# Blockwise cross-attention, then a top-1 expert feed-forward layer with ternary weights

A Trainium2 kernel in raw Bass, and a series of changes to it. Each change is traced through the code, then its result is given.

The first loop runs over 256-token chunks, with attention in tiles of 128 tokens. PE projects, scores and attends, DVE takes maxima, divides and routes tokens to experts, ACT takes exponentials and copies PSUM results to SBUF, and SP and GpSimd move data. Work of several chunks overlaps in each body, and the PSUM banks `A`, `ST`, `AV`, `M0`, `M1` and `M2` are shared among stages by counting semaphores such as `max_done`, `e_done` and `negmaxT_ready`. Beside the chunks, nine feed-forward weight blocks are made ternary: ACT takes absolute values and signs, PE sums the absolute values, and DVE's `thresholds` and `quantise` turn the sums and signs into `t1` and `t2`, the last three blocks being summed inside the loop. A second loop then runs the expert layers over row tiles once `weights_done` has reached `BLOCKS`.

## The inputs

The reference program's inputs, by name, type and shape:

~~~text
x: float32 [64, 64, 128]
ctx_1024: float32 [64, 64, 128]
L0_xattn_Wq: float32 [128, 128]
L0_xattn_bq: float32 [128]
L0_xattn_Wk: float32 [128, 128]
L0_xattn_bk: float32 [128]
L0_xattn_Wv: float32 [128, 128]
L0_xattn_bv: float32 [128]
L0_xattn_Wo: float32 [128, 128]
L0_xattn_bo: float32 [128]
L0_ffn_shared_w1: float32 [256, 128]
L0_ffn_shared_w2: float32 [128, 256]
L0_ffn_expert_w1: float32 [8, 256, 128]
L0_ffn_expert_w2: float32 [8, 128, 256]
L0_ffn_router_w: float32 [8, 128]
L0_ffn_ln_gamma: float32 [128]
L0_ffn_ln_beta: float32 [128]
~~~

## The kernel

This version passes the check below. Parts that the changes do not touch are left out, as marked.

~~~python
from contextlib import ExitStack
import concourse.bass as bass
from concourse import mybir
ALU = mybir.AluOpType
ACT = mybir.ActivationFunctionType
X = mybir.AxisListType.X
F32 = mybir.dt.float32
F16 = mybir.dt.float16
BF16 = mybir.dt.bfloat16
I32 = mybir.dt.int32
P = 128
D = 128
S = 64
HEADS, HD = 16, 8
QUADS = HEADS // 4
TILE = 128
CH = 256
NB = CH // S
EXPERTS = 8
FE = 256
BLOCKS = EXPERTS + 1
LN_EPS = 1e-5
VW = HD + 1
LNE = 4.1588830833596715
ROW = 2 * D + 4
GATE, TOKEN = 2 * D, 2 * D + 1
def block_program(nc, x_in, ctx_in, wts_in, ffn_in, out):
    TOKENS = out.shape[0]
    NCH = TOKENS // CH
    NT = TOKENS // TILE
    SLOTS = -(-((TOKENS + EXPERTS * (TILE - 1)) // TILE) // 8) * 8
    STEPS = SLOTS // 2
    ROWBUFS = 6
    assert (STEPS - 8) % ROWBUFS == 0
    NOWHERE = float(2 * TOKENS)
    SCALE = float(HD) ** -0.5
    WB = 6
    SLOTS3 = 3
    qk_dram = nc.dram_tensor("qk_terms", (SLOTS3, 2, 4, 4, 32, CH), F16).ap()
    by_expert = nc.dram_tensor("rows_by_expert", (EXPERTS * TOKENS, ROW), F32).ap()
    with ExitStack() as stack:
        def sb(name, shape, dt=F32):
            return stack.enter_context(nc.sbuf_tensor(name, shape, dt))
        def sem(name):
            return stack.enter_context(nc.semaphore(name))
# ... lines 46 to 149 left out
        banks = [stack.enter_context(nc.psum_tensor(f"bank{i}", [P, 512], F32)) for i in range(8)]
        A = banks[0:2]
        ST = banks[2:4]
        AV = banks[4]
        M0, M1, M2 = banks[5:8]
        XT = (banks[0], banks[7])
        F1 = ((banks[1], banks[2]), (banks[3], banks[4]))
        YY = (banks[5], banks[6])
# ... lines 158 to 237 left out
        LATE = NCH + 2
        LATER = {3: 6, 4: 7, 5: 8}
        def chunks(eng, body):
            for c in range(LATE):
                body(c, c % 2, c)
        def twos(c, r, shift):
            return (c + (shift + 2 - (r + shift) % 2)) * 8
        def uses(c):
            return (c // SLOTS3 + 1) * 16
        def carry_waits(eng):
            eng.sem_inc(carried, 1)
        def v_sums(hp):
            return M1[64 * hp:64 * hp + 64, 0:CH].rearrange("p (x d) -> p x d", d=HD)
        def v_part(r, hp, lo=0, hi=HD):
            return v_t[64 * hp:64 * hp + 64, r].rearrange("p b pr hp d -> p hp (b pr) d")[:, hp, :, lo:hi]
        def has(j):
            return 0 <= j < NCH
        GROUPS = ((0, 1), (1, 4), (4, 8), (8, NCH))
        def group_of(k):
            return [g for g, (lo, hi) in enumerate(GROUPS) if lo <= k < hi][0]
# ... lines 258 to 267 left out
        def _(sp):
            def load_x(g):
                lo, hi = GROUPS[g]
                sp.dma_start(x_all[:, lo:hi].rearrange("p c t d -> p (c t d)"), x_in[:, lo * CH:hi * CH]).then_inc(x_loaded[g], 16)
            def load_c(g):
                lo, hi = GROUPS[g]
                sp.dma_start(c_t[:, lo:hi].rearrange("p c n -> p (c n)"), ctx_in[:, lo * CH:hi * CH]).then_inc(c_loaded[g], 16)
            def load_ffn_weights(g):
                sp.dma_start(w_in[:, 3 * g:3 * g + 3].rearrange("p e l f -> p (e l f)"),
                             ffn_in[:, 3 * g * 2 * FE:(3 * g + 3) * 2 * FE]).then_inc(ffn_w_loaded[g], 16)
            load_x(0)
            sp.dma_start(wts[:, :], wts_in).then_inc(wts_loaded, 16)
# ... lines 280 to 293 left out
            def load_terms(c):
# ... lines 295 to 298 left out
                if c >= SLOTS3:
                    for hh in range(2):
                        sp.wait_ge(st_done[hh], (c - SLOTS3 + 1) * 2)
                sp.dma_start(q_t[:, s], qk_dram[s, 0].rearrange("m t (d q) n -> (m t d) q n", q=QUADS)).then_inc(terms_loaded[s], 16)
                for m in range(4):
                    sp.dma_start(k_t[32 * m:32 * m + 32, s, :, :, m, :].rearrange("p q b s -> p (q b) s"),
                                 qk_dram[s, 1, m].rearrange("t (d q) (b s) -> (t d) (q b) s", q=QUADS, s=S)).then_inc(terms_loaded[s], 16)
            store_terms(0)
            sp.wait_ge(k_zeroed, 1)
# ... lines 308 to 316 left out
            def clear_regions():
                for e in range(EXPERTS):
                    sp.dma_start(by_expert[e * TOKENS:e * TOKENS + TILE], zeros[:, :]).then_inc(region_cleared, 16)
            def body(c, r, k):
                if k == 0:
                    load_x(3)
                    load_c(3)
                if k == 1:
                    clear_regions()
                    load_ffn_weights(2)
                if has(k + 3):
                    store_terms(c + 3)
                if has(k + 2):
                    if k == 0:
                        sp.wait_ge(k_zeroed, 3)
                    load_terms(c + 2)
# ... lines 333 to 336 left out
            def body(u, m, k):
                if k >= 2:
                    sp.wait_ge(h_turned, u - 1)
                    carry_waits(sp)
                sp.wait_ge(rows_free, u + 1)
                carry_waits(sp)
                for i in range(2):
                    row = sp.value_load(tab[0:1, 0, bass.ds(u * 2 + i, 1)], min_val=0, max_val=EXPERTS * TOKENS - TILE)
                    sp.dma_start(in_rows[:, m, i, :], by_expert[bass.ds(row, TILE), :]).then_inc(rows_loaded[m % 2], 16)
# ... lines 346 to 349 left out
        def _(pool):
            n = [0]
            def then(ins):
                n[0] += 1
                ins.then_inc(pchain, 1)
                pool.wait_ge(pchain, n[0])
# ... lines 356 to 378 left out
            def x_scale(c, r, k):
# ... lines 380 to 383 left out
                pool.wait_ge(rstd_done, c * 2 + 1)
                nc.gpsimd.tensor_tensor(nmr[:, r], negmean[:, r], rstd[:, r], ALU.mult).then_inc(rstd_done, 1)
            for c in range(2):
                x_scale(c, c, c)
# ... lines 388 to 406 left out
            def number_tokens(c, r, k):
# ... lines 408 to 411 left out
                nc.gpsimd.iota(rows[:, r, :, TOKEN], pattern=[[TILE, 2]], base=c * CH, channel_multiplier=1,
                               allow_small_or_imprecise_dtypes=True).then_inc(token_done, 1)
            def scatter(c, r, k):
                pool.wait_ge(dest_done, c + 1)
# ... lines 416 to 423 left out
            def body(c, r, k):
                if has(k - 1):
                    if k >= 3:
                        pool.wait_ge(x2_done, c - 2)
                    nc.gpsimd.tensor_tensor(x_res[:, 1 - r], x_all[:, c - 1], b_row[:, :].unsqueeze(1).to_broadcast([P, 2, D]),
                                            ALU.add).then_inc(res_ready, 1)
                if has(k + 4):
                    x_scale(c + 4, r, k + 4)
                if has(k - 2):
                    add_seen(c - 2, k - 2)
                if has(k - 1):
                    scale2(c - 1, k - 1)
                if has(k - 2):
                    number_tokens(c - 2, r, k - 2)
                    scatter(c - 2, r, k - 2)
# ... lines 439 to 451 left out
        def _(pe):
# ... lines 453 to 460 left out
            def proj_q(c, r):
                pe.wait_ge(xT_ready, c + 1)
                mm(M0[:, 0:CH], wT[:, 0, :], xT[:, r, :], start=True, stop=True).then_inc(q_proj, 1)
            def proj_k(c, k, before_it):
                pe.wait_ge(c_loaded[group_of(k)], 16)
                before_it()
                mm(M1[:, 0:CH], wT[:, 1, :], c_t[:, c], start=True, stop=True).then_inc(k_proj, 1)
            def proj_v(c, before_it):
                before_it()
# ... lines 470 to 474 left out
                last.then_inc(v_proj, 1)
            def scores_a(T, i, hh):
                s = T // 2 % SLOTS3
                pe.wait_ge(terms_loaded[s], uses(T // 2) * 5)
                if T >= 1:
                    pe.wait_ge(max_done[hh], T)
                for b in range(2):
                    for q in (2 * hh, 2 * hh + 1):
                        t0 = i * TILE + b * S
                        last = mm(A[hh][b * S:(b + 1) * S, (q % 2) * 256:(q % 2 + 1) * 256],
                                  q_t[:, s, q, t0:t0 + S], k_t[:, s, q, 2 * i + b].rearrange("p m s -> p (m s)"), start=True, stop=True,
                                  skip_group_check=True)
                last.then_inc(a_done[hh], 1)
            def turn_negmax(T, i, before_it):
                before_it()
                for hh in range(2):
                    pe.wait_ge(max_done[hh], T + 1)
                tr(M2[:, :].bitcast(BF16)[:, 0:P], negmax[:, i, :], identb[:, :]).then_inc(negmax_turned, 1)
            def scores_st(T, i, hh):
                s = T // 2 % SLOTS3
                pe.wait_ge(negmaxT_ready, T + 1)
                if T >= 1:
                    pe.wait_ge(e_done[hh], T)
                for pr in range(4):
                    pair = 4 * hh + pr
                    q, m = pair // 2, (pair % 2) * 2
                    mm(ST[hh][:, pr * 128:(pr + 1) * 128], sel[:, pair].rearrange("p a b -> p (a b)"), negmaxT[:, i, :],
                       start=True, stop=False, skip_group_check=True)
                    for b in range(2):
                        t0 = i * TILE + b * S
                        last = mm(ST[hh][:, pr * 128 + b * S:pr * 128 + (b + 1) * S],
                                  k_t[:, s, q, 2 * i + b, m:m + 2, :].rearrange("p m s -> p (m s)"), q_t[:, s, q, t0:t0 + S],
                                  start=False, stop=True, skip_group_check=True)
                last.then_inc(st_done[hh], 1)
            def attend(T, r, i):
                for hh in range(2):
                    pe.wait_ge(e_done[hh], T + 1)
                pe.wait_ge(v_done, T // 2 * 2 + 2)
                if T >= 1:
                    pe.wait_ge(attn_done, T)
                for pair in range(HEADS // 2):
                    for b in range(2):
                        last = mm(AV[64 * b:64 * b + 64, pair * 2 * VW:(pair + 1) * 2 * VW], e_t[:, i, pair // 4, pair % 4, b, :],
                                  v_t[:, r, 2 * i + b, pair].rearrange("p a b -> p (a b)"), start=True, stop=True,
                                  skip_group_check=True)
                last.then_inc(av_done, 1)
            def turn_attn(c, r, before_it):
                pe.wait_ge(attn_done, (c + 1) * 2)
                before_it()
                carry_waits(pe)
                for i in range(2):
                    last = tr(M1[:, i * P:(i + 1) * P], attn[:, r, i].rearrange("p a b -> p (a b)"), ident[:, :])
                last.then_inc(attn_turned, 1)
            def proj_o(c, before_it):
                pe.wait_ge(attnT_ready, c + 1)
                before_it()
                for i in range(2):
                    last = mm(M0[:, i * P:(i + 1) * P], attnT[:, i * P:(i + 1) * P], woT[:, :], start=True, stop=True)
                last.then_inc(y_done, 1)
            def turn_n2(c, r, before_it):
                pe.wait_ge(n2_done, (c + 1) * 2)
                before_it()
                for i in range(2):
                    last = tr(M1[:, i * P:(i + 1) * P], rows[:, r, i, 0:D], ident[:, :])
                last.then_inc(n2_turned, 1)
            def route(c, before_it):
                pe.wait_ge(hT_ready, c + 1)
                before_it()
                for i in range(2):
                    last = mm(M2[:, i * EXPERTS:(i + 1) * EXPERTS], hT32[:, i * TILE:(i + 1) * TILE], rwT[:, :],
                              start=True, stop=True)
                last.then_inc(logits_done, 1)
            def count(c, k, before_it):
                pe.wait_ge(onehot_done, c + 1)
                if k >= 3:
                    pe.wait_ge(seen_done, c)
                before_it()
                mm(M2[:, 0:EXPERTS], before[:, :], onehot_b[:, 0, :], start=True, stop=False)
                mm(M2[:, 0:EXPERTS], ones_b[:, :], seen[:, :], start=False, stop=True)
                mm(M2[:, EXPERTS:2 * EXPERTS], before[:, :], onehot_b[:, 1, :], start=True, stop=False)
                mm(M2[:, EXPERTS:2 * EXPERTS], ones_b[:, :], onehot_b[:, 0, :], start=False, stop=False)
                mm(M2[:, EXPERTS:2 * EXPERTS], ones_b[:, :], seen[:, :], start=False, stop=True).then_inc(pos_done, 1)
            nothing = lambda: None
            def sums(e, bank):
                pe.wait_ge(w_abs_done, e + 1)
                mm(bank[:, 0:FE], ones[:, :], w_abs[:, e % WB, 0, :], start=True, stop=True, skip_group_check=True)
                for n in range(2):
                    mm(bank[:, FE:FE + D], ones[:, :], w_abs[:, e % WB, 1, n * D:(n + 1) * D], start=(n == 0), stop=(n == 1),
                       skip_group_check=True)
                for n in range(2):
                    last = mm(bank[:, FE + D + n:FE + D + n + 1], w_abs[:, e % WB, 0, n * P:(n + 1) * P], ones[:, 0:1], start=True, stop=True,
                              skip_group_check=True)
                last.then_inc(w_sums_done, 1)
            pe.wait_ge(wts_loaded, 16)
            pe.wait_ge(consts, 1)
            proj_k(0, 0, nothing)
            turn_x(0, 0, 0)
            proj_q(0, 0)
            pe.wait_ge(q_lo_done, 1)
            turn_x(1, 1, 1)
            proj_q(1, 1)
            proj_k(1, 1, lambda: pe.wait_ge(k_lo_done, 1))
            mm(M2[:, 0:D], bv_col[:, 0:1].to_broadcast([P, P]), woT[:, :], start=True, stop=True).then_inc(bv_proj, 1)
            for e in range(3):
                sums(e, (ST[0], ST[1], AV)[e])
            proj_v(0, lambda: (pe.wait_ge(q_lo_done, 2), pe.wait_ge(k_lo_done, 2)))
            turn_x(2, 0, 2)
            proj_q(2, 0)
            proj_k(2, 2, lambda: pe.wait_ge(v_done, 2))
            for e in range(3, 6):
                pe.wait_ge(thr_done, e - 2)
                sums(e, (ST[0], ST[1], AV)[e - 3])
            pe.wait_ge(bo_ready, 1)
            scores_a(0, 0, 0)
            scores_a(0, 0, 1)
            turn_negmax(0, 0, nothing)
            pe.wait_ge(thr_done, 6)
            def body(c, r, k):
                if has(k - 1):
                    if k - 1 in LATER:
                        pe.wait_ge(thr_done, LATER[k - 1] + 1)
                    attend(c * 2 - 1, 1 - r, 1)
                if has(k + 3):
                    if k < 2:
                        pe.wait_ge(q_lo_done, c + 3)
                    turn_x(c + 3, 1 - r, k + 3)
                if has(k + 1):
                    proj_v(c + 1, lambda: pe.wait_ge(attnT_ready, c - 1) if has(k - 2)
                           else pe.wait_ge(k_lo_done, c + 3))
                if has(k):
                    scores_a(c * 2 + 1, 1, 0)
                if has(k + 3):
                    proj_q(c + 3, 1 - r)
                if has(k):
                    scores_st(c * 2, 0, 1)
                if has(k - 2):
                    turn_n2(c - 2, r, lambda: pe.wait_ge(v_done, (c + 2) * 2) if has(k + 1)
                            else pe.wait_ge(attnT_ready, c - 1))
                if has(k):
                    scores_a(c * 2 + 1, 1, 1)
                    scores_st(c * 2, 0, 0)
                if has(k + 3):
                    proj_k(c + 3, k + 3, lambda: pe.wait_ge(hT_ready, c - 1) if has(k - 2)
                           else pe.wait_ge(v_done, (c + 2) * 2))
                if has(k - 2):
                    route(c - 2, lambda: pe.wait_ge(negmaxT_ready, c * 2 + 1) if has(k)
                          else pe.wait_ge(dest_done, c - 2))
                if has(k):
                    attend(c * 2, r, 0)
                    turn_negmax(c * 2 + 1, 1, lambda: pe.wait_ge(shifted_done, c - 1) if has(k - 2)
                                else pe.wait_ge(negmaxT_ready, c * 2 + 1))
                if has(k - 1):
                    turn_attn(c - 1, 1 - r, lambda: pe.wait_ge(k_lo_done, c + 4) if has(k + 3)
                              else pe.wait_ge(hT_ready, c - 1) if has(k - 2)
                              else pe.wait_ge(v_done, (c + 2) * 2))
                if has(k - 2):
                    count(c - 2, k, lambda: pe.wait_ge(negmaxT_ready, c * 2 + 2) if has(k)
                          else pe.wait_ge(shifted_done, c - 1))
                if has(k + 1):
                    scores_a(c * 2 + 2, 0, 1)
                    scores_a(c * 2 + 2, 0, 0)
                if k in LATER:
                    pe.wait_ge(attn_done, c * 2 + 1)
                    sums(LATER[k], AV)
                if has(k):
                    scores_st(c * 2 + 1, 1, 1)
                if has(k - 1):
                    proj_o(c - 1, lambda: pe.wait_ge(q_lo_done, c + 4) if has(k + 3)
                           else pe.wait_ge(x2_done, c - 1))
                if has(k):
                    scores_st(c * 2 + 1, 1, 0)
                if has(k + 1):
                    turn_negmax(c * 2 + 2, 0, lambda: pe.wait_ge(dest_done, c - 1) if has(k - 2)
                                else pe.wait_ge(negmaxT_ready, c * 2 + 2))
            chunks(pe, body)
            pe.wait_ge(seen_done, NCH)
            pe.wait_ge(dest_done, NCH)
            mm(M2[:, 0:EXPERTS], ones_b[:, :], seen[:, :], start=True, stop=True).then_inc(counts_done, 1)
            pe.wait_ge(attn_done, NT)
            def experts_of(u):
                return [pe.value_load(tab[0:1, 1, bass.ds(u * 2 + i, 1)], min_val=0, max_val=EXPERTS - 1) for i in range(2)]
            def turn_h(u, m, k):
                r = m % 2
                pe.wait_ge(rows_loaded[m % 2], twos(u, m % 2, 0) * 2)
                if k >= 2:
                    pe.wait_ge(h32_done, u - 1)
                for i in range(2):
                    last = tr(XT[r][:, i * TILE:(i + 1) * TILE], in_rows[:, m, i, 0:D], ident[:, :])
                last.then_inc(h_turned, 1)
            def layer1(u, r, k, experts):
# ... lines 665 to 667 left out
                for c in range(2):
                    for n, h in enumerate((h_hi, h_lo)):
                        last = mm(F1[r][0][:, c * CH:(c + 1) * CH], t1[:, 0, c, :], h[:, r, :], start=(n == 0), stop=(n == 1))
                last.then_inc(f1_done, 1)
                for i, e in enumerate(experts):
                    for c in range(2):
                        for n, h in enumerate((h_hi, h_lo)):
                            last = mm(F1[r][1][:, c * CH + i * TILE:c * CH + (i + 1) * TILE],
                                      t1[:, bass.ds(e + 1, 1), c, :].rearrange("p a b -> p (a b)"),
                                      h[:, r, i * TILE:(i + 1) * TILE], start=(n == 0), stop=(n == 1))
                last.then_inc(f1_done, 1)
            def layer2(u, r, k, experts):
                if k >= 2:
                    pe.wait_ge(o_done, u - 1)
                for w in range(2):
                    pe.wait_ge(g32_done, u * 2 + 1 + w)
                    for i, e in enumerate(experts):
                        o = YY[r][:, (2 * w + i) * D:(2 * w + i + 1) * D]
                        for c in range(2):
                            wt = t2[:, 0, c, :] if w == 0 else t2[:, bass.ds(e + 1, 1), c, :].rearrange("p a b -> p (a b)")
                            last = mm(o, g32[:, r, w, c, i * TILE:(i + 1) * TILE], wt, start=(c == 0), stop=(c == 1))
                last.then_inc(f2_done, 1)
            def body(u, m, k):
                r = m % 2
                if k + 1 < STEPS:
                    turn_h(u + 1, (m + 1) % ROWBUFS, k + 1)
                if k in (4, STEPS - 4):
                    loaded[1 - r] = experts_of(u - 1)
                loaded[r] = experts_of(u)
                layer1(u, r, k, loaded[r])
                if k >= 1:
                    layer2(u - 1, 1 - r, k - 1, loaded[1 - r])
            loaded = [None, None]
            pe.wait_ge(tab_done, 1)
            turn_h(0, 0, 0)
            pe.wait_ge(weights_done, BLOCKS)
            steps(pe, body)
            layer2(STEPS - 1, 1, STEPS - 1, loaded[1])
        @block.scalar
        def _(act):
# ... lines 708 to 720 left out
            def abs_and_sign(e):
                act.wait_ge(ffn_w_loaded[e // 3], 16)
                if e >= WB:
                    act.wait_ge(w_sums_done, e - WB + 1)
                    act.wait_ge(weights_done, e - WB + 1)
                fn(w_abs[:, e % WB].rearrange("p a b -> p (a b)"), w_in[:, e].rearrange("p a b -> p (a b)"), ACT.Abs)
                fn(w_sign[:, e % WB].rearrange("p a b -> p (a b)"), w_in[:, e].rearrange("p a b -> p (a b)"), ACT.Sign).then_inc(w_abs_done, 1)
            def q_hi(c, r, k):
                act.wait_ge(q_proj, c + 1)
# ... lines 730 to 745 left out
            def keep_negmaxT(T, i, k):
                act.wait_ge(negmax_turned, T + 1)
                if k >= 1:
                    for hh in range(2):
                        act.wait_ge(st_done[hh], T - 1)
                fn(negmaxT[:, i, :], M2[:, :].bitcast(BF16)[:, 0:P], ACT.Copy).then_inc(negmaxT_ready, 1)
            def exponentials(T, i, k, hh):
                act.wait_ge(st_done[hh], T + 1)
# ... lines 754 to 756 left out
            def keep_attnT(c):
                act.wait_ge(attn_turned, c + 1)
                fn(attnT[:, :], M1[:, 0:CH], ACT.Copy).then_inc(attnT_ready, 1)
            def keep_hT(c):
                act.wait_ge(n2_turned, c + 1)
                fn(hT32[:, :], M1[:, 0:CH], ACT.Identity, bias=ln_col[:, 1:2], scale=ln_col[:, 0:1]).then_inc(hT_ready, 1)
# ... lines 763 to 783 left out
            def body(c, r, k):
                if has(k + 3):
                    keep_xT(c + 3, 1 - r, k + 3)
                if has(k + 1):
                    keep_v(c + 1, 1 - r, k + 1)
                if has(k + 3):
                    q_hi(c + 3, 1 - r, k + 3)
                if has(k - 2):
                    keep_hT(c - 2)
                if has(k):
                    exponentials(c * 2, 0, 2 * k, 1)
                if has(k + 3):
                    k_hi(c + 3, 1 - r, k + 3)
                if has(k):
                    exponentials(c * 2, 0, 2 * k, 0)
                if has(k - 2):
                    act.wait_ge(shifted_done, c - 1)
                    fn(expo[:], shifted[:], ACT.Exp).then_inc(expo_done, 1)
                if has(k):
                    keep_negmaxT(c * 2 + 1, 1, k)
                if has(k - 1):
                    keep_attnT(c - 1)
                if has(k):
                    exponentials(c * 2 + 1, 1, 2 * k + 1, 1)
                if has(k + 4):
                    normalise(c + 4, r, k + 4)
                if has(k + 1):
                    keep_negmaxT(c * 2 + 2, 0, k + 1)
                if has(k):
                    exponentials(c * 2 + 1, 1, 2 * k + 1, 0)
                if k + 1 in LATER:
                    abs_and_sign(LATER[k + 1])
# ... lines 816 to 834 left out
            def body(u, m, k):
                r = m % 2
                experts = [act.value_load(tab[0:1, 1, bass.ds(u * 2 + i, 1)], min_val=0, max_val=EXPERTS - 1) for i in range(2)]
                if k + 1 < STEPS:
                    keep_h(u + 1, 1 - r, k + 1)
                silus(u, r, k, experts)
# ... lines 841 to 844 left out
        def _(dve):
            n = [0]
            v = nc.vector
            def then(ins):
                n[0] += 1
                ins.then_inc(chain, 1)
                dve.wait_ge(chain, n[0])
# ... lines 852 to 860 left out
            def x_moments(c, r, k):
                dve.wait_ge(x_loaded[group_of(k)], 16)
                for i in range(2):
                    v.bn_stats(stats[:, i, :], x_all[:, c, i, :]).then_inc(st_chain, 1)
# ... lines 865 to 871 left out
            def x_eps(c, r):
                dve.wait_ge(st_chain, c * 4 + 4)
                v.tensor_scalar(negmean[:, r], mv[:, r, :, 0], -1.0, None, ALU.mult)
                v.tensor_scalar(veps[:, r], mv[:, r, :, 1], LN_EPS, None, ALU.add).then_inc(stats_done, 1)
            def x_stats(c, r, k):
                x_moments(c, r, k)
                x_aggregate(c, r, k)
                x_eps(c, r)
# ... lines 880 to 887 left out
            def maxima(T, i, k, hh):
                dve.wait_ge(a_done[hh], T + 1)
                if k >= 1:
                    dve.wait_ge(negmax_turned, T - 1)
                v.tensor_reduce(negmax[:, i, 8 * hh:8 * hh + 8], A[hh][:, :].rearrange("p (a b) -> p a b", b=S),
                                X, ALU.max, negate=True).then_inc(max_done[hh], 1)
            av = AV[:, 0:HEADS * VW].rearrange("p (h d) -> p h d", d=VW)
            def denominators(T):
                dve.wait_ge(av_done, T + 1)
                v.reciprocal(rden[:, :], av[:, :, HD]).then_inc(rden_done, 1)
            def divide(T, r, i):
                dve.wait_ge(rden_done, T + 1)
                v.tensor_tensor(attn[:, r, i], av[:, :, 0:HD], rden[:, :].unsqueeze(2).to_broadcast([P, HEADS, HD]),
                                ALU.mult).then_inc(attn_done, 1)
            def residual(c, r, k):
                dve.wait_ge(y_done, c + 1)
                dve.wait_ge(res_ready, c + 1)
                if k >= 2:
                    dve.wait_ge(scattered[r], twos(c, r, -2) * 2)
                v.tensor_tensor(rows[:, r, :, D:2 * D], M0[:, 0:CH].rearrange("p (a b) -> p a b", a=2), x_res[:, r],
                                ALU.add).then_inc(x2_done, 1)
            def moments2(c, r):
                dve.wait_ge(x2_done, c + 1)
                for i in range(2):
                    v.bn_stats(stats2[:, i, :], rows[:, r, i, D:2 * D]).then_inc(st2_chain, 1)
# ... lines 913 to 919 left out
            def variance2(c):
                dve.wait_ge(st2_chain, c * 4 + 4)
                v.tensor_scalar(w2var[:, :], mv2[:, :, 1], 1.0 + LN_EPS, LN_EPS * LN_EPS, ALU.mult, ALU.add).then_inc(stats2_done, 1)
            def normalise2(c, r):
                dve.wait_ge(rstd2_done, c + 1)
                for i in range(2):
                    v.tensor_scalar(rows[:, r, i, 0:D], rows[:, r, i, D:2 * D], mv2[:, i, 0:1], rstd2[:, i:i + 1],
                                    ALU.subtract, ALU.mult).then_inc(n2_done, 1)
            lg = M2[:, 0:2 * EXPERTS].rearrange("p (a b) -> p a b", a=2)
            wide = lambda a: a.unsqueeze(2).to_broadcast([P, 2, EXPERTS])
            def pick_top(c):
                dve.wait_ge(logits_done, c + 1)
                v.tensor_reduce(top[:, :], lg, X, ALU.max).then_inc(pick_chain, 1)
            def pick_shift(c, k):
                dve.wait_ge(pick_chain, c * 3 + 1)
# ... lines 935 to 937 left out
            def pick_rank(c):
                dve.wait_ge(shifted_done, c + 1)
                v.scalar_tensor_tensor(is_top[:], shifted[:], 0.0, rank8[:, :].unsqueeze(1).to_broadcast([P, 2, EXPERTS]),
                                       ALU.is_equal, ALU.mult).then_inc(pick_chain, 1)
            def pick_first(c):
                dve.wait_ge(pick_chain, c * 3 + 2)
                v.tensor_reduce(first[:, :], is_top[:], X, ALU.max).then_inc(pick_chain, 1)
            def pick_onehot(c, k):
                dve.wait_ge(pick_chain, c * 3 + 3)
                if k >= 1:
                    dve.wait_ge(seen_done, c)
                v.tensor_tensor(onehot_b[:], is_top[:], wide(first[:, :]), ALU.is_equal).then_inc(onehot_done, 1)
            def gate_sum(c):
                dve.wait_ge(expo_done, c + 1)
                v.tensor_reduce(expsum[:, :], expo[:], X, ALU.add).then_inc(gate_chain, 1)
            def gate(c, r):
                dve.wait_ge(gate_chain, c + 1)
                v.reciprocal(rows[:, r, :, GATE], expsum[:, :]).then_inc(row_done, 1)
            def place_pick(c):
                dve.wait_ge(pos_done, c + 1)
                v.tensor_tensor(pos8m[:], M2[:, 0:2 * EXPERTS].rearrange("p (a b) -> p a b", a=2), onehot_b[:],
                                ALU.mult).then_inc(place_chain, 1)
            def place_rows(c, r):
                dve.wait_ge(place_chain, c + 1)
                with nc.allow_low_precision(reason="whole numbers below 2 ** 24"):
                    v.tensor_reduce(dest[:, r, :], pos8m[:], X, ALU.add).then_inc(dest_done, 1)
            def thresholds(e, bank):
                j = e % WB
                dve.wait_ge(w_sums_done, e + 1)
                if e >= WB:
                    dve.wait_ge(weights_done, e - WB + 1)
                v.tensor_scalar(thr1[:, j, :], bank[:, 0:FE], 0.5 / D, 0.5e-5, ALU.mult, ALU.max)
                v.tensor_scalar(s1[:, 2 * e:2 * e + 2], bank[:, FE + D:FE + D + 2], 1.0 / D, 1e-5, ALU.mult, ALU.max)
                v.tensor_scalar(thr2[:, j, :], bank[:, FE:FE + D], 0.5 / FE, 0.5e-5, ALU.mult, ALU.max).then_inc(thr_done, 1)
            def quantise(e):
                j, o = e % WB, e % 2
                dve.wait_ge(thr_done, e + 1)
                dve.wait_ge(w_abs_done, e + 1)
                if e >= 2:
                    dve.wait_ge(weights_done, e - 1)
                over1, over2 = w_over[:, o, 0, :], w_over[:, o, 1, :].rearrange("p (c d) -> p c d", d=D)
                sign2 = w_sign[:, j, 1, :].rearrange("p (c d) -> p c d", d=D)
                rows2 = thr2[:, j, :].unsqueeze(1).to_broadcast([P, 2, D])
                v.tensor_tensor(over2, w_abs[:, j, 1, :].rearrange("p (c d) -> p c d", d=D), rows2, ALU.is_gt).then_inc(chain, 1)
                v.tensor_tensor(over1, w_abs[:, j, 0, :], thr1[:, j, :], ALU.is_gt).then_inc(chain, 1)
                dve.wait_ge(chain, n[0] + 1)
                v.scalar_tensor_tensor(w2_two[:, o], over2, 2.0, sign2, ALU.mult, ALU.mult).then_inc(chain, 1)
                dve.wait_ge(chain, n[0] + 2)
                v.tensor_tensor(t1[:, e].rearrange("p c f -> p (c f)"), over1, w_sign[:, j, 0, :], ALU.mult)
                dve.wait_ge(chain, n[0] + 3)
                v.tensor_tensor(t2[:, e], w2_two[:, o], rows2, ALU.mult).then_inc(weights_done, 1)
                n[0] += 3
            dve.wait_ge(wts_loaded, 16)
# ... lines 991 to 998 left out
            dve.wait_ge(bv_proj, 1)
            v.tensor_tensor(b_row[:, :], M2[:, 0:D], bo_row[:, :], ALU.add).then_inc(bo_ready, 1)
            for e in range(3):
                thresholds(e, (ST[0], ST[1], AV)[e])
            q_lo(2, 0)
            k_lo(2, 0)
            quantise(0)
            for e in range(3, 6):
                thresholds(e, (ST[0], ST[1], AV)[e - 3])
            for half in range(2):
                maxima(0, 0, 0, half)
            quantised = {0: (1, 2), 1: (3, 4), 2: (5,)}
            def body(c, r, k):
                if has(k - 1):
                    denominators(c * 2 - 1)
                    if k - 1 >= 2:
                        dve.wait_ge(attn_turned, c - 2)
                    divide(c * 2 - 1, 1 - r, 1)
                if has(k + 4):
                    x_moments(c + 4, r, k + 4)
                if has(k - 2):
                    normalise2(c - 2, r)
                if has(k + 4):
                    x_aggregate(c + 4, r, k + 4)
                    x_eps(c + 4, r)
                if has(k + 3):
                    q_lo(c + 3, 1 - r)
                if has(k):
                    maxima(c * 2 + 1, 1, k, 0)
                    maxima(c * 2 + 1, 1, k, 1)
                if has(k - 2):
                    pick_top(c - 2)
                    pick_shift(c - 2, k - 2)
                    pick_rank(c - 2)
                if has(k + 3):
                    k_lo(c + 3, 1 - r)
                if has(k - 2):
                    pick_first(c - 2)
                    pick_onehot(c - 2, k - 2)
                    gate_sum(c - 2)
                if has(k):
                    denominators(c * 2)
                if has(k - 2):
                    gate(c - 2, r)
                if has(k):
                    if k >= 2:
                        dve.wait_ge(attn_turned, c - 1)
                    divide(c * 2, r, 0)
                if has(k - 2):
                    place_pick(c - 2)
                    place_rows(c - 2, r)
                if has(k + 1):
                    maxima(c * 2 + 2, 0, k + 1, 1)
                    maxima(c * 2 + 2, 0, k + 1, 0)
                if k in LATER:
                    thresholds(LATER[k], AV)
                if has(k - 1):
                    residual(c - 1, 1 - r, k - 1)
                    moments2(c - 1, 1 - r)
                    aggregate2(c - 1, k - 1)
                    variance2(c - 1)
                for e in quantised.get(k, ()):
                    quantise(e)
                if k in LATER:
                    quantise(LATER[k])
            chunks(dve, body)
            row8 = lambda a: a.unsqueeze(1).to_broadcast([P, SLOTS, EXPERTS])
            col8 = lambda a: a.unsqueeze(2).to_broadcast([P, SLOTS, EXPERTS])
            dve.wait_ge(counts_done, 1)
            then(v.tensor_tensor(cnt[:, :], M2[:, 0:EXPERTS], region8[:, :], ALU.subtract))
            then(v.tensor_tensor(over[:], cnt[:, :].unsqueeze(2).to_broadcast([P, EXPERTS, NT]), thr[:], ALU.is_gt))
            then(v.tensor_reduce(tiles8[:, :], over[:], X, ALU.add))
            then(v.tensor_tensor(prod8[:], tiles8[:, :].unsqueeze(1).to_broadcast([P, EXPERTS, EXPERTS]), tri8[:], ALU.mult))
            v.tensor_tensor(next8[:, 0:EXPERTS - 1], cnt[:, 1:EXPERTS], cnt[:, 0:EXPERTS - 1], ALU.subtract)
            v.tensor_scalar(next8[:, EXPERTS - 1:EXPERTS], cnt[:, EXPERTS - 1:EXPERTS], -1.0, None, ALU.mult)
            then(v.tensor_reduce(upto8[:, :], prod8[:], X, ALU.add))
            then(v.tensor_tensor(sl_ge[:], col8(slot_no[:, :]), row8(upto8[:, :]), ALU.is_ge))
            v.tensor_reduce(sl_e[:, :], sl_ge[:], X, ALU.add)
            v.tensor_tensor(sl_m[:], sl_ge[:], row8(tiles8[:, :]), ALU.mult)
            then(v.tensor_tensor(sl_m2[:], sl_ge[:], row8(next8[:, :]), ALU.mult))
            v.tensor_reduce(sl_start[:, :], sl_m[:], X, ALU.add)
            then(v.tensor_reduce(sl_n0[:, :], sl_m2[:], X, ALU.add))
            then(v.tensor_scalar(sl_n[:, :], sl_n0[:, :], cnt[:, 0:1], None, ALU.add))
            v.tensor_scalar(sl_last[:, :], sl_n[:, :], -float(TILE), 0.0, ALU.add, ALU.max)
            then(v.tensor_tensor(sl_j[:, :], slot_no[:, :], sl_start[:, :], ALU.subtract))
            then(v.tensor_scalar(sl_j[:, :], sl_j[:, :], float(TILE), None, ALU.mult))
            then(v.tensor_tensor(sl_off[:, :], sl_j[:, :], sl_last[:, :], ALU.min))
            v.tensor_scalar(sl_ec[:, :], sl_e[:, :], float(EXPERTS - 1), None, ALU.min)
            then(v.tensor_scalar(sl_row[:, :], sl_off[:, :], part_no[:, 0:1], None, ALU.add))
            v.tensor_tensor(sl_v1[:, :], sl_row[:, :], sl_j[:, :], ALU.is_ge)
            then(v.tensor_tensor(sl_v2[:, :], sl_row[:, :], sl_n[:, :], ALU.is_lt))
            then(v.tensor_tensor(valid[:, :], sl_v1[:, :], sl_v2[:, :], ALU.mult))
            then(v.scalar_tensor_tensor(sl_base[:, :], sl_ec[:, :], float(TOKENS), sl_off[:, :], ALU.mult, ALU.add))
            then(v.tensor_copy(tab[0:1, 0, :], sl_base[0:1, :]))
            v.tensor_copy(tab[0:1, 1, :], sl_ec[0:1, :]).then_inc(tab_done, 1)
# ... lines 1094 to 1100 left out
            def finish_rows(u, m, k):
# ... lines 1102 to 1106 left out
                for i in range(2):
                    v.scalar_tensor_tensor(o_part[:, i, :], YY[r][:, (2 + i) * D:(3 + i) * D], in_rows[:, m, i, GATE:GATE + 1],
                                           in_rows[:, m, i, D:2 * D], ALU.mult, ALU.add).then_inc(part_done, 1)
                v.scalar_tensor_tensor(o_idx_f[:, :], in_rows[:, m, :, TOKEN], -NOWHERE, valid[:, bass.ds(u * 2, 2)],
                                       ALU.add, ALU.mult).then_inc(o_chain, 1)
                dve.wait_ge(part_done, u * 2 + 2)
                if k >= 2:
# ... lines 1114 to 1118 left out
            def body(u, m, k):
                r = m % 2
                if k + 1 < STEPS:
                    split_h(u + 1, 1 - r, k + 1)
                if k >= 1:
                    finish_rows(u - 1, (m + ROWBUFS - 1) % ROWBUFS, k - 1)
            dve.wait_ge(tab_done, 1)
            split_h(0, 0, 0)
            steps(dve, body)
            finish_rows(STEPS - 1, (STEPS - 1) % ROWBUFS, STEPS - 1)
WTS = 5 * P + 13
def kernel(**inputs):
    import numpy as np
    import concourse.bacc as bacc
    from concourse.bass_utils import run_bass_kernel_spmd
    nc = bacc.Bacc("TRN2", target_bir_lowering=False, num_devices=1)
    a = {name: np.asarray(value) for name, value in inputs.items()}
    shape = a["x"].shape
    xin = {k: a["L0_xattn_" + k] for k in ("Wq", "bq", "Wk", "bk", "Wv", "bv", "Wo", "bo")}
    heads_last = lambda m: m.reshape(-1, QUADS, 4, HD).transpose(0, 2, 3, 1).reshape(-1, P)
    pairs = lambda m: m.reshape(-1, QUADS, 2, 2, HD).transpose(0, 3, 1, 2, 4).reshape(-1, P)
    col = lambda b: b.reshape(P, 1)
    wts = np.concatenate([heads_last(xin["Wq"].T), heads_last(xin["Wk"].T), pairs(xin["Wv"].T), xin["Wo"].T,
                          np.broadcast_to(xin["bo"], (P, D)), a["L0_ffn_router_w"].T,
                          col(heads_last(xin["bq"][None])), col(heads_last(xin["bk"][None])), col(xin["bv"]),
                          col(a["L0_ffn_ln_gamma"]), col(a["L0_ffn_ln_beta"])], axis=1)
    w1 = [a["L0_ffn_shared_w1"]] + list(a["L0_ffn_expert_w1"])
    w2 = [a["L0_ffn_shared_w2"]] + list(a["L0_ffn_expert_w2"])
    ffn = np.concatenate([np.concatenate([u.T, w.T.reshape(2, P, D).transpose(1, 0, 2).reshape(P, FE)], axis=1)
                          for u, w in zip(w1, w2)], axis=1)
    arrays = {"in_x": a["x"].reshape(-1, P, D).transpose(1, 0, 2).reshape(P, -1),
              "in_ctx": a["ctx_1024"].reshape(-1, D).T, "in_wts": wts, "in_ffn": ffn}
    arrays = {name: np.ascontiguousarray(value) for name, value in arrays.items()}
    args = [nc.dram_tensor(name, value.shape, mybir.dt.from_np(value.dtype), kind="ExternalInput").ap() for name, value in arrays.items()]
    args.append(nc.dram_tensor("out", (shape[0] * shape[1], shape[2]), F32, kind="ExternalOutput").ap())
    block_program(nc, *args)
    r = run_bass_kernel_spmd(nc, [arrays], core_ids=[0])
    return r.results[0]["out"].reshape(shape)
~~~

## The check

Each version is built for the chip and then run in the instruction-level simulator with its race detector on. The run must end, and the outputs must be finite and agree with the reference within bounds. A version can fail by a data race (a PSUM bank conflict among them), a semaphore race, a deadlock, NaN or inf, wrong values, a read of memory that it has not written, or a refusal by the build. The simulator fills memory that was never written with NaN and refuses most reads of bytes that still belong to an earlier tile.

## Change 1, to the kernel above

~~~diff
--- before.py
+++ after.py
@@ -555,6 +555,17 @@
                 mm(M2[:, EXPERTS:2 * EXPERTS], ones_b[:, :], onehot_b[:, 0, :], start=False, stop=False)
                 mm(M2[:, EXPERTS:2 * EXPERTS], ones_b[:, :], seen[:, :], start=False, stop=True).then_inc(pos_done, 1)
             nothing = lambda: None
+            def late_sums(e):
+                pe.wait_ge(w_abs_done, e + 1)
+                pe.wait_ge(thr_done, e)
+                mm(M2[:, 64:64 + FE], ones[:, :], w_abs[:, e % WB, 0, :], start=True, stop=True, skip_group_check=True)
+                for n in range(2):
+                    mm(M2[:, 64 + FE:64 + FE + D], ones[:, :], w_abs[:, e % WB, 1, n * D:(n + 1) * D], start=(n == 0), stop=(n == 1),
+                       skip_group_check=True)
+                for n in range(2):
+                    last = mm(M2[:, 64 + FE + D + n:64 + FE + D + n + 1], w_abs[:, e % WB, 0, n * P:(n + 1) * P], ones[:, 0:1],
+                              start=True, stop=True, skip_group_check=True)
+                last.then_inc(w_sums_done, 1)
             def sums(e, bank):
                 pe.wait_ge(w_abs_done, e + 1)
                 mm(bank[:, 0:FE], ones[:, :], w_abs[:, e % WB, 0, :], start=True, stop=True, skip_group_check=True)
@@ -591,8 +602,6 @@
             pe.wait_ge(thr_done, 6)
             def body(c, r, k):
                 if has(k - 1):
-                    if k - 1 in LATER:
-                        pe.wait_ge(thr_done, LATER[k - 1] + 1)
                     attend(c * 2 - 1, 1 - r, 1)
                 if has(k + 3):
                     if k < 2:
@@ -633,9 +642,6 @@
                 if has(k + 1):
                     scores_a(c * 2 + 2, 0, 1)
                     scores_a(c * 2 + 2, 0, 0)
-                if k in LATER:
-                    pe.wait_ge(attn_done, c * 2 + 1)
-                    sums(LATER[k], AV)
                 if has(k):
                     scores_st(c * 2 + 1, 1, 1)
                 if has(k - 1):
@@ -646,6 +652,8 @@
                 if has(k + 1):
                     turn_negmax(c * 2 + 2, 0, lambda: pe.wait_ge(dest_done, c - 1) if has(k - 2)
                                 else pe.wait_ge(negmaxT_ready, c * 2 + 2))
+                if k in LATER:
+                    late_sums(LATER[k])
             chunks(pe, body)
             pe.wait_ge(seen_done, NCH)
             pe.wait_ge(dest_done, NCH)
@@ -964,11 +972,16 @@
             def thresholds(e, bank):
                 j = e % WB
                 dve.wait_ge(w_sums_done, e + 1)
-                if e >= WB:
-                    dve.wait_ge(weights_done, e - WB + 1)
                 v.tensor_scalar(thr1[:, j, :], bank[:, 0:FE], 0.5 / D, 0.5e-5, ALU.mult, ALU.max)
                 v.tensor_scalar(s1[:, 2 * e:2 * e + 2], bank[:, FE + D:FE + D + 2], 1.0 / D, 1e-5, ALU.mult, ALU.max)
                 v.tensor_scalar(thr2[:, j, :], bank[:, FE:FE + D], 0.5 / FE, 0.5e-5, ALU.mult, ALU.max).then_inc(thr_done, 1)
+            def late_thresholds(e):
+                j = e % WB
+                dve.wait_ge(w_sums_done, e + 1)
+                dve.wait_ge(weights_done, e - WB + 1)
+                v.tensor_scalar(thr1[:, j, :], M2[:, 64:64 + FE], 0.5 / D, 0.5e-5, ALU.mult, ALU.max)
+                v.tensor_scalar(s1[:, 2 * e:2 * e + 2], M2[:, 64 + FE + D:64 + FE + D + 2], 1.0 / D, 1e-5, ALU.mult, ALU.max)
+                v.tensor_scalar(thr2[:, j, :], M2[:, 64 + FE:64 + FE + D], 0.5 / FE, 0.5e-5, ALU.mult, ALU.max).then_inc(thr_done, 1)
             def quantise(e):
                 j, o = e % WB, e % 2
                 dve.wait_ge(thr_done, e + 1)
@@ -1050,8 +1063,6 @@
                 if has(k + 1):
                     maxima(c * 2 + 2, 0, k + 1, 1)
                     maxima(c * 2 + 2, 0, k + 1, 0)
-                if k in LATER:
-                    thresholds(LATER[k], AV)
                 if has(k - 1):
                     residual(c - 1, 1 - r, k - 1)
                     moments2(c - 1, 1 - r)
@@ -1060,6 +1071,7 @@
                 for e in quantised.get(k, ()):
                     quantise(e)
                 if k in LATER:
+                    late_thresholds(LATER[k])
                     quantise(LATER[k])
             chunks(dve, body)
             row8 = lambda a: a.unsqueeze(1).to_broadcast([P, SLOTS, EXPERTS])
~~~

The change moves the weight sums of the blocks in LATER from AV to M2 columns 64 to 449, issuing them at the end of PE bodies 3, 4 and 5 and reading them in late_thresholds. Two things are to be checked: whether those columns stay disjoint from the live negmax, route and count outputs in M2, and whether PE, ACT and DVE accesses to M2 are ordered around late_sums and late_thresholds.

`M2` is `banks[7]`. `turn_negmax` writes 128 two-byte elements there, fp32 columns 0 to 63; `route` and `count` write columns 0 to 15. `late_sums` writes 256 + 128 + 2 columns from 64, so 64 to 449 of 512. The columns are disjoint. The Trainium skill's PSUM page, however, has two engines collide on one bank and quadrant whichever columns they touch, so an order is still needed.

In body k = 3 PE issues `turn_negmax(8, 0, ...)` and then `late_sums(6)`, which waits only for `w_abs_done` 7 and `thr_done` 6. The first comes from `abs_and_sign(6)` in ACT's body 2, the second from the six blocks before the loop. ACT's copy `keep_negmaxT(8, 0, 4)` waits for `negmax_turned` 9 and `st_done` 7, all raised by PE instructions ahead of `late_sums`. `late_thresholds` waits for `w_sums_done` 7 and `weights_done` 1, and neither follows that copy.

So `negmax_turned` 9 releases ACT's read of bank 7 just as PE goes on to five matmuls into it. No line makes `late_sums` wait for `negmaxT_ready` 9. Both use all 128 partitions: a data race, and a possible collision on the chip.

Verdict: it fails with a data race.

Result: the version failed with a data race.

~~~text
PsumBankConflict: PSUM bank conflict (core 0): Activation READ(bank7) and the earlier PE WRITE(bank7) both use PSUM bank 7, partitions 0-31, and nothing orders them: the earlier instruction is PE instruction #519 and engine Activation is only synchronized with PE instructions through #514. Two engines may not access one 2048-byte PSUM bank within the same 32-partition quadrant at the same time, reads included and whether or not their bytes overlap (here partitions 0-127 on PE and 0-127 on Activation): the bank is one single-ported RAM per partition and the hardware does not arbitrate. On trn2 the NEFF runs to completion and NRT reports TRAINIUM_NC_ERROR_TYPE_PSUM_COLLISION (NRT_EXEC_COMPLETED_WITH_ERR, code 1004), a colliding read can return corrupted data and a colliding Activation or DVE write is mostly dropped; measured for every pairing of a PE write, an Activation read or write and a DVE read or write in one block, clean across quadrants and across banks. Order the two with a semaphore wait, or put them on different banks. (neuron-cc's scheduler fences such pairs, in a pass concourse does not run; Tile serializes the accesses to each PSUM bank.)
[cut]
~~~

## Change 2, to the kernel above

~~~diff
--- before.py
+++ after.py
@@ -1039,17 +1039,19 @@
                 if has(k):
                     denominators(c * 2)
                 if has(k - 2):
-                    gate(c - 2, r)
+                    gate_sum(c - 2)
                 if has(k):
                     if k >= 2:
                         dve.wait_ge(attn_turned, c - 1)
                     divide(c * 2, r, 0)
                 if has(k - 2):
-                    place_pick(c - 2)
-                    place_rows(c - 2, r)
+                    gate(c - 2, r)
                 if has(k + 1):
                     maxima(c * 2 + 2, 0, k + 1, 1)
                     maxima(c * 2 + 2, 0, k + 1, 0)
+                if has(k - 2):
+                    place_pick(c - 2)
+                    place_rows(c - 2, r)
                 if k in LATER:
                     thresholds(LATER[k], AV)
                 if has(k - 1):
@@ -1059,8 +1061,6 @@
                     variance2(c - 1)
                 for e in quantised.get(k, ()):
                     quantise(e)
-                if k in LATER:
-                    quantise(LATER[k])
             chunks(dve, body)
             row8 = lambda a: a.unsqueeze(1).to_broadcast([P, SLOTS, EXPERTS])
             col8 = lambda a: a.unsqueeze(2).to_broadcast([P, SLOTS, EXPERTS])
@@ -1135,7 +1135,7 @@
     a = {name: np.asarray(value) for name, value in inputs.items()}
     shape = a["x"].shape
     xin = {k: a["L0_xattn_" + k] for k in ("Wq", "bq", "Wk", "bk", "Wv", "bv", "Wo", "bo")}
-    heads_last = lambda m: m.reshape(-1, QUADS, 4, HD).transpose(0, 2, 3, 1).reshape(-1, P)
+    heads_last = lambda m: m.reshape(-1, QUADS, 4, HD).transpose(0, 3, 2, 1).reshape(-1, P)
     pairs = lambda m: m.reshape(-1, QUADS, 2, 2, HD).transpose(0, 3, 1, 2, 4).reshape(-1, P)
     col = lambda b: b.reshape(P, 1)
     wts = np.concatenate([heads_last(xin["Wq"].T), heads_last(xin["Wk"].T), pairs(xin["Wv"].T), xin["Wo"].T,
~~~

The change puts gate_sum where gate stood, moves gate after divide and place_pick and place_rows after maxima, drops quantise(LATER[k]), and reorders axes in heads_last. Two things are to be checked: whether gate's wait on gate_chain covers every gate_sum write to expsum, and whether weights_done still reaches the BLOCKS count that PE waits for.

The call `gate_sum(c - 2)` after `pick_onehot(c - 2, k - 2)` is kept, so the body now emits `gate_sum` twice per chunk. Each call waits for `expo_done` c + 1, reduces `expo` into `expsum` and adds one to `gate_chain`. Between the two stands at most `denominators(c * 2)`, which waits on `av_done`. The wait on `gate_chain` is in `gate`, behind both calls, so no semaphore orders the second write of `expsum` after the first. This is met at k = 2, for chunk 0: a data race on `expsum`. Both reductions write equal sums, so this overlap alone would not spoil a value on a chip. The counts slip too: `gate(1, r)` asks for 2, which chunk 0 alone supplies.

`weights_done` gets one increment from `quantise(0)` and five from `quantised`, six in all, while `pe.wait_ge(weights_done, BLOCKS)` asks for nine and can never pass. `heads_last` now puts HD outside the four members, while `load_terms` reads `(m t d) q` with the member outermost, so the heads are mixed. Both faults show later: that PE wait stands after `chunks(pe, body)`, and values are compared at the end.

Verdict: it fails with a data race.

Result: the version failed with a data race.

~~~text
RaceCondition: Single-core race (core 0)
WRITE(expsum) without proper synchronization with prior op WRITE(expsum) which is DVE instruction #142, but this WRITE is only synchronized with DVE instructions through #140.
Prior Instruction I-7834 : DVE TensorReduce wait:S[expo_done]>=1 out=[dt.float32@expsum_set:[[2, 128], [1, 2]]] in=[dt.float32@expo_set:[[16, 128], [8, 2], [1, 8]]] op=AluOpType.add axis=AxisListType.X  update:S[gate_chain]++1
Current Instruction I-7838 : DVE TensorReduce wait:S[expo_done]>=1 out=[dt.float32@expsum_set:[[2, 128], [1, 2]]] in=[dt.float32@expo_set:[[16, 128], [8, 2], [1, 8]]] op=AluOpType.add axis=AxisListType.X  update:S[gate_chain]++1
~~~

## Change 3, to the kernel above

~~~diff
--- before.py
+++ after.py
@@ -964,8 +964,6 @@
             def thresholds(e, bank):
                 j = e % WB
                 dve.wait_ge(w_sums_done, e + 1)
-                if e >= WB:
-                    dve.wait_ge(weights_done, e - WB + 1)
                 v.tensor_scalar(thr1[:, j, :], bank[:, 0:FE], 0.5 / D, 0.5e-5, ALU.mult, ALU.max)
                 v.tensor_scalar(s1[:, 2 * e:2 * e + 2], bank[:, FE + D:FE + D + 2], 1.0 / D, 1e-5, ALU.mult, ALU.max)
                 v.tensor_scalar(thr2[:, j, :], bank[:, FE:FE + D], 0.5 / FE, 0.5e-5, ALU.mult, ALU.max).then_inc(thr_done, 1)
~~~

The change removes the wait on weights_done that thresholds made for blocks numbered WB and above. Two things are to be checked: whether quantise(e - WB) has finished reading slot e % WB of thr1 and thr2 before thresholds overwrites it, and whether the weights_done waits in the quantise calls ahead of thresholds on DVE reach at least e - WB + 1.

`thr1` and `thr2` have WB = 6 slots, so `thresholds` for blocks 6, 7 and 8 overwrites slots 0, 1 and 2, which `quantise` of blocks 0, 1 and 2 reads. There the two comparisons read the thresholds and add to `chain`. The last instruction, which reads `rows2` into `t2[:, e]`, waits for all three `chain` increments and adds to `weights_done`, so that count marks the end of the slot's reads. A kept chain of waits carries it: `thresholds(e, bank)` waits for `w_sums_done` e + 1, `sums` gives that only after `w_abs_done` e + 1, and `abs_and_sign(e)` gives that only after its own `act.wait_ge(weights_done, e - WB + 1)`. These are the removed counts, 1, 2 and 3.

On DVE itself, `quantise(5)` in body 2 waits for `weights_done` 4 ahead of `thresholds` of block 6 in body 3. `quantise(6)` waits for 5 ahead of block 7, and `quantise(7)` for 6 ahead of block 8. The needs are 1, 2 and 3. `s1` is indexed by `2 * e` and reuses no slot. Every overwrite stays ordered behind the old reads.

Verdict: it passes the check.

Result: the version passed the check.

## Change 4, to the kernel above

~~~diff
--- before.py
+++ after.py
@@ -611,8 +611,8 @@
                     turn_n2(c - 2, r, lambda: pe.wait_ge(v_done, (c + 2) * 2) if has(k + 1)
                             else pe.wait_ge(attnT_ready, c - 1))
                 if has(k):
+                    scores_st(c * 2, 0, 0)
                     scores_a(c * 2 + 1, 1, 1)
-                    scores_st(c * 2, 0, 0)
                 if has(k + 3):
                     proj_k(c + 3, k + 3, lambda: pe.wait_ge(hT_ready, c - 1) if has(k - 2)
                            else pe.wait_ge(v_done, (c + 2) * 2))
@@ -620,6 +620,8 @@
                     route(c - 2, lambda: pe.wait_ge(negmaxT_ready, c * 2 + 1) if has(k)
                           else pe.wait_ge(dest_done, c - 2))
                 if has(k):
+                    if k == 0:
+                        pe.wait_ge(thr_done, 3)
                     attend(c * 2, r, 0)
                     turn_negmax(c * 2 + 1, 1, lambda: pe.wait_ge(shifted_done, c - 1) if has(k - 2)
                                 else pe.wait_ge(negmaxT_ready, c * 2 + 1))
@@ -627,12 +629,12 @@
                     turn_attn(c - 1, 1 - r, lambda: pe.wait_ge(k_lo_done, c + 4) if has(k + 3)
                               else pe.wait_ge(hT_ready, c - 1) if has(k - 2)
                               else pe.wait_ge(v_done, (c + 2) * 2))
+                if has(k + 1):
+                    scores_a(c * 2 + 2, 0, 1)
+                    scores_a(c * 2 + 2, 0, 0)
                 if has(k - 2):
                     count(c - 2, k, lambda: pe.wait_ge(negmaxT_ready, c * 2 + 2) if has(k)
                           else pe.wait_ge(shifted_done, c - 1))
-                if has(k + 1):
-                    scores_a(c * 2 + 2, 0, 1)
-                    scores_a(c * 2 + 2, 0, 0)
                 if k in LATER:
                     pe.wait_ge(attn_done, c * 2 + 1)
                     sums(LATER[k], AV)
~~~

The change issues scores_st(c * 2, 0, 0) before scores_a(c * 2 + 1, 1, 1), moves the next chunk's scores_a calls ahead of count, and adds a thr_done wait before the first attend. Two things are to be checked: whether every PE wait in the new order is met by work that does not itself wait on later PE instructions, and whether max_done and e_done still protect A and ST from early overwrites.

`scores_st(c * 2, 0, 0)` waits for `negmaxT_ready` 2c + 1, already awaited by `scores_st(c * 2, 0, 1)` above it, and for `e_done[0]` 2c, which belongs to an `exponentials` call in ACT's body c - 1, fed by PE's body c - 1. Neither needs the `scores_a` now behind it. The moved `scores_a(c * 2 + 2, ...)` calls wait for `max_done[hh]` 2c + 2, which `turn_negmax(c * 2 + 1, ...)` has just demanded. DVE issues those maxima before `pick_top`, so `count` plays no part. The `terms_loaded` wait of the moved calls is for chunk c + 1, which PE projects in body c - 2 or before the loop and SP loads ahead of its body c. `count` still needs `onehot_done`, which DVE raises before `place_pick` waits for `pos_done`. PE passed `pe.wait_ge(thr_done, 6)` before its first body, so the new wait for 3 holds at once.

`maxima(T, ...)` is increment T + 1 of `max_done[hh]`, so the wait for T inside `scores_a` keeps `A[hh]` until tile T - 1 is read. The wait for `e_done[hh]` T inside `scores_st` does the same for `ST[hh]`. Both waits move with their matmuls. `scores_a(c * 2 + 1, 1, 1)` still precedes that tile's `scores_st`, and the Trainium skill's TensorE page has matmuls complete in program order, so `st_done` still covers its reads of `q_t` and `k_t`.

Verdict: it passes the check.

Result: the version passed the check.
